# A change to a kernel

A Trainium2 kernel in raw Bass. Each change is traced through the code before it is run; then its result is given, and at the end why.

## The inputs

From the reference program:

~~~python
kernel_name = 'mk_adaln_d1_jaxref_r4_9dfe2f'
~~~

The reference program's inputs, by name, type and shape:

~~~text
L0_attn_x: float32 [4, 512, 512]
L0_attn_wq_down: float32 [512, 192]
L0_attn_wq_up: float32 [192, 2048]
L0_attn_wq_rope: float32 [192, 1024]
L0_attn_wkv_down: float32 [512, 128]
L0_attn_wk_up: float32 [128, 2048]
L0_attn_wv_up: float32 [128, 2048]
L0_attn_wk_rope: float32 [512, 64]
L0_attn_wo: float32 [2048, 512]
L0_ffn_router_w: float32 [16, 512]
L0_ffn_w_gate: float32 [16, 512, 352]
L0_ffn_w_up: float32 [16, 512, 352]
L0_ffn_w_down: float32 [16, 352, 512]
L0_ffn_sh_gate: float32 [512, 1408]
L0_ffn_sh_up: float32 [512, 1408]
L0_ffn_sh_down: float32 [1408, 512]
L0_ffn_sh_gate_w: float32 [512, 1]
L0_c: float32 [4, 512]
L0_wmod: float32 [512, 3072]
~~~

## The kernel

This version passes the check below. Parts that the changes do not touch are left out, as marked.

~~~python
from contextlib import ExitStack
import concourse.bass as bass
from concourse import mybir
F32 = mybir.dt.float32
F32R = mybir.dt.float32r
BF16 = mybir.dt.bfloat16
U32 = mybir.dt.uint32
I32 = mybir.dt.int32
ALU = mybir.AluOpType
ACT = mybir.ActivationFunctionType
AX = mybir.AxisListType
P = 128
B, L, H = 4, 512, 512
NH, HD, RD = 16, 128, 64
QR, KVR = 192, 128
E, TOPK, IM, ISH = 16, 4, 352, 1408
N = B * L
KC = H // P
TT = L // P
NT = N // P
QX = QR - P
SCALE = 1.0 / float(HD + RD) ** 0.5
EPS = 1e-5
MASKED = -1e30
NMOD = 6
HG = 4
NG = NH // HG
# ... lines 28 to 30 left out
RW = E + 1
TS = 256
TILES = N * TOPK // TS + E
CHUNKS = TILES * TS // P
IC = [(0, 128), (128, 128), (256, 96)]
NI = len(IC)
WIDTH = [max(256, (i + 1) * P) for i in range(TT)]
def r32(ap):
    return ap.bitcast(F32)
# ... lines 40 to 43 left out
def hold(eng, sem, value, passed):
    eng.wait_ge(sem, value)
    eng.sem_inc(passed, 1)
def setup_block(nc, t, d):
    with ExitStack() as ctx:
        def sb(name, shape, dt=F32):
            return ctx.enter_context(nc.sbuf_tensor(name, shape, dt))
        def sem(name):
            return ctx.enter_context(nc.semaphore(name))
# ... lines 53 to 59 left out
        mod_rows = sb("mod_rows", [B, 4, H])
# ... lines 61 to 72 left out
        ps = ctx.enter_context(nc.psum_tensor("ps_setup", [P, 8, 512], F32))
# ... lines 74 to 80 left out
        wo_loaded = [sem(f"wo_loaded{quarter}") for quarter in range(NG)]
# ... lines 82 to 110 left out
        def load_wo(sp, quarter):
            first = quarter * HG
            sp.dma_start(wo[:, first % (2 * HG):first % (2 * HG) + HG, :],
                         d["wo"].rearrange("(h p) n -> p h n", p=HD)[:, first:first + HG, :]).then_inc(
                wo_loaded[quarter], 16)
        @block.sync
        def _(sp):
            sp.dma_start(c_row[:, :], d["c"]).then_inc(c_loaded, 16)
            sp.dma_start(t["ident"][:, :], d["ident"]).then_inc(consts_loaded, 16)
# ... lines 120 to 127 left out
            for h in range(NH):
# ... lines 129 to 131 left out
                sp.dma_start(r32(d["head_w"][h]), r32(head_w[:, h % 2, :, :].rearrange("p s c -> p (s c)"))).then_inc(
# ... lines 133 to 136 left out
            for par in range(2):
                sp.wait_ge(head_stored[par], 16 * NH // 2)
# ... lines 139 to 157 left out
        def _(act):
# ... lines 159 to 171 left out
            for dst, src, at, width in pieces:
                act.dma_start(down_raw[:, :, dst:dst + width], src[:, :, at:at + width]).then_inc(down_loaded, 16)
            act.dma_start(rw_row[0:E, :], d["router_w"]).then_inc(router_loaded, 16)
            act.dma_start(rw_row[E:RW, :], d["sh_gate_w"].rearrange("n a -> a n")).then_inc(router_loaded, 16)
            for name in ("rope_q", "rope_kc", "rope_ks"):
                act.dma_start(t[name][:, :], d[name]).then_inc(tables_loaded, 16)
            for h in range(NH):
# ... lines 179 to 182 left out
                nc.scalar.activation(head_w[:, h % 2, 2, :], ps[:, M_PS[h % 2], P:2 * P], ACT.Copy).then_inc(m_hi, 1)
                act.wait_ge(o_mm, h + 1)
                nc.scalar.activation(t["wo_hi"][:, h, :], ps[:, O_PS[h % 2], :], ACT.Copy).then_inc(o_hi, 1)
# ... lines 186 to 191 left out
            act.dma_start(d["mod_rows"], mod_rows[:, :, :]).then_inc(gates_stored, 16)
            act.wait_ge(gates_stored, 16)
        def turn(pe, h):
            if h % (NH // 2) == 0:
                pe.wait_ge(up_loaded[h // (NH // 2)], 64)
            if h >= 2:
                pe.wait_ge(turned_copied, h - 1)
            cols = slice(h * HD, (h + 1) * HD)
            bank = T_PS[h % 2]
            ident = t["ident"]
            nc.tensor.transpose(ps[:, bank, 0:P], wq_up[:, cols], ident[:, :])
            nc.tensor.transpose(ps[:, bank, P:P + QX], wq_up1[:, cols], ident[0:QX, 0:QX])
            nc.tensor.transpose(ps[:, bank, P + QX:2 * P], wq_up1[:, cols], ident[0:QX, 0:QX])
            nc.tensor.transpose(ps[:, bank, 2 * P:3 * P], wk_up[:, cols], ident[:, :])
            nc.tensor.transpose(ps[:, bank, 3 * P:4 * P], wv_up[:, cols], ident[:, :]).then_inc(turned, 1)
        @block.tensor
        def _(pe):
# ... lines 209 to 215 left out
            for h in range(NH):
# ... lines 217 to 226 left out
                if h % HG == 0:
                    pe.wait_ge(wo_loaded[h // HG], 16)
# ... lines 229 to 253 left out
        def split_products(dve, h):
            dve.wait_ge(m_hi, h + 1)
            nc.vector.tensor_tensor(head_w[:, h % 2, 1, :], ps[:, M_PS[h % 2], 0:P], r32(head_w[:, h % 2, 0, :]),
                                    ALU.subtract).then_inc(m_lo, 1)
            nc.vector.tensor_tensor(head_w[QX:P, h % 2, 2, :], ps[QX:P, M_PS[h % 2], P:2 * P],
                                    r32(head_w[QX:P, h % 2, 2, :]), ALU.subtract).then_inc(m_lo, 1)
            dve.wait_ge(rope_hi, h + 1)
            for half in range(2):
                out = slice(half * RD, (half + 1) * RD)
                nc.vector.tensor_tensor(head_w[QX:P, h % 2, 5, out], wqr1[QX:P, h * RD:(h + 1) * RD],
                                        r32(head_w[QX:P, h % 2, 5, out]), ALU.subtract).then_inc(rope1_lo, 1)
            dve.wait_ge(o_hi, h + 1)
            nc.vector.tensor_tensor(t["wo_lo"][:, h, :], ps[:, O_PS[h % 2], :], r32(t["wo_hi"][:, h, :]),
                                    ALU.subtract).then_inc(o_lo, 1)
        def take_mod(dve, j):
# ... lines 269 to 275 left out
            if kind < 2:
                nc.vector.tensor_scalar_add(mod_rows[:, 2 + kind, :], ps[0:B, C_PS, :], float(kind)).then_inc(
# ... lines 278 to 281 left out
            nc.vector.scalar_tensor_tensor(gate_abs[:, :], gate_row[:, :], -1.0, gate_row[:, :],
                                           ALU.mult, ALU.max).then_inc(gate_step, 1)
            nc.vector.tensor_scalar(gate_sgn[:, :], gate_row[:, :], 0.0, 2.0, ALU.is_ge,
                                    ALU.mult).then_inc(gate_step, 1)
# ... lines 286 to 288 left out
            nc.vector.scalar_tensor_tensor(mod_rows[:, half, :], gate_sgn[:, :], -1.0, gate_abs[:, :],
                                           ALU.add, ALU.mult).then_inc(gates_ready, 1)
        @block.vector
        def _(dve):
# ... lines 293 to 296 left out
            nc.vector.reciprocal(c_silu[:, :], c_silu[:, :]).then_inc(c_step, 1)
            dve.wait_ge(c_step, 2)
            nc.vector.tensor_tensor(c_silu[:, :], c_row[:, :], c_silu[:, :], ALU.mult).then_inc(c_step, 1)
            dve.wait_ge(consts_loaded, 32)
            nc.vector.tensor_copy(t["mask"][:, :], mask_f[:, :]).then_inc(mask_ready, 1)
            nc.vector.tensor_copy(t["ident_b"][:, :], t["ident"][:, :]).then_inc(mask_ready, 1)
# ... lines 303 to 305 left out
            for h in range(NH):
# ... lines 307 to 314 left out
                if h == NMOD + 1:
                    dve.wait_ge(router_mm, 1)
                    nc.vector.tensor_copy(t["router_T"][:, :, :].rearrange("p k e -> p (k e)"),
                                          ps[:, R_PS, 0:KC * RW]).then_inc(router_ready, 1)
# ... lines 319 to 322 left out
                if 2 <= h <= KC + 1:
                    dve.wait_ge(down_hi, h - 1)
                    nc.vector.tensor_tensor(t["down_lo"][:, h - 2, :], down_raw[:, h - 2, :],
                                            r32(t["down_hi"][:, h - 2, :]), ALU.subtract).then_inc(down_lo, 1)
            split_products(dve, NH - 1)
def attention_block(nc, t, d):
    with ExitStack() as ctx:
        def sb(name, shape, dt=F32):
            return ctx.enter_context(nc.sbuf_tensor(name, shape, dt))
        def sem(name):
            return ctx.enter_context(nc.semaphore(name))
# ... lines 334 to 345 stand in the diff
        q0_hi = sb("q0_hi", [P, L], F32R)
        q0_lo = sb("q0_lo", [P, L], F32R)
        q1_hi2 = sb("q1_hi2", [P, L], F32R)
        q1_lo = sb("q1_lo", [QX, L], F32R)
        kv_hi = sb("kv_hi", [P, L], F32R)
        kv_lo = sb("kv_lo", [P, L], F32R)
        kr_hi = sb("kr_hi", [P, L], F32R)
        kr_lo = sb("kr_lo", [P, L], F32R)
        v_hi = sb("v_hi", [P, TT, KVR], F32R)
        v_lo = sb("v_lo", [P, TT, KVR], F32R)
        head_w = sb("head_w_in", [P, 2, SLOTS, P], F32R)
        qc_hi = sb("qc_hi", [P, 2, L], F32R)
        qc_lo = sb("qc_lo", [P, 2, L], F32R)
        qr_full = sb("qr_full", [P, L])
        qr_hi = sb("qr_hi", [P, 2, L], F32R)
        qr_lo = sb("qr_lo", [P, 2, L], F32R)
        mx = sb("mx", [P, 2, TT])
        nmx = sb("nmx", [P, 2, TT])
        sums = sb("sums", [P, 2, TT])
        rsum = sb("rsum", [P, 2, TT])
        pt_hi = sb("pt_hi", [P, TT, L], F32R)
        pt_lo = sb("pt_lo", [P, TT, L], F32R)
        gated = sb("gated", [P, 2, H])
        ps = ctx.enter_context(nc.psum_tensor("ps_attn", [P, 8, 512], F32))
        QC, QRP, S0, PT, CT = 0, 1, 2, 6, 7
        PROJ = [0, 1, 6, 7, 2]
        x_loaded = sem("x_loaded")
        ga_loaded = sem("ga_loaded")
        head_loaded = [sem(f"head_loaded{par}") for par in range(2)]
        x1_stored = sem("x1_stored")
        h2_stored = sem("h2_stored")
        mod_loaded = sem("mod_loaded")
        scaled_ready = sem("scaled_ready")
# ... lines 379 to 385 stand in the diff
        mod_ready = sem("mod_ready")
        full_ready = sem("full_ready")
        h_hi_ready = sem("h_hi_ready")
        h_lo_ready = sem("h_lo_ready")
        proj_mm = sem("proj_mm")
        lat_hi = sem("lat_hi")
        lat_lo = sem("lat_lo")
        kv_full_ready = sem("kv_full_ready")
        kr_parts = sem("kr_parts")
        kr_full_ready = sem("kr_full_ready")
# ... lines 396 to 402 stand in the diff
        qr_hi_ready = sem("qr_hi_ready")
        qr_lo_ready = sem("qr_lo_ready")
        qc_hi_ready = sem("qc_hi_ready")
        qc_lo_ready = sem("qc_lo_ready")
        scores_mm = sem("scores_mm")
        mx_ready = sem("mx_ready")
        nmx_ready = sem("nmx_ready")
        exp_done = sem("exp_done")
# ... lines 411 to 414 left out
        pt_lo_ready = sem("pt_lo_ready")
        ctx_mm = sem("ctx_mm")
        ctx_hi_ready = sem("ctx_hi_ready")
        ctx_lo_ready = sem("ctx_lo_ready")
        out_mm = sem("out_mm")
        gated_ready = sem("gated_ready")
# ... lines 421 to 427 stand in the diff
                for semaphore in seeded:
                    pool.sem_inc(semaphore, 1)
        def after(eng, semaphore, n):
            eng.wait_ge(semaphore, n + 1)
        block = ctx.enter_context(nc.Block())
        def steps(eng, b, step):
            step(b, 0, 0, first=True)
            with eng.Fori(0, NG - 1) as g:
                for j in range(1, HG + 1):
                    step(b, g * HG + j, j)
            for j in range(1, HG + 1):
                step(b, (NG - 1) * HG + j, j, last=(j >= HG - 1), tail=(j == HG))
        def at_head(b, k):
# ... lines 441 to 470 stand in the diff
                for part, ready, name in ((h_hi, h_hi_ready, "h2_hi"), (h_lo, h_lo_ready, "h2_lo")):
# ... lines 472 to 477 stand in the diff
        def _(pool):
# ... lines 479 to 485 stand in the diff
            def rope_low(b, k, par):
                n = at_head(b, k)
                pool.wait_ge(qr_hi_ready, n + 1)
                nc.gpsimd.tensor_tensor(qr_lo[:, par, :], qr_full[:, :], r32(qr_hi[:, par, :]),
                                        ALU.subtract).then_inc(qr_lo_ready, 1)
# ... lines 491 to 497 stand in the diff
                        nc.gpsimd.tensor_tensor(xt[:, tile, :], xt[:, tile, :], gated[:, tile % 2, :],
                                                ALU.add).then_inc(x_added, 1)
            with pool.Fori(0, B) as b:
                after(pool, h2_stored, b * 48)
                h_lows(b * 2)
                pool.wait_ge(kr_parts, b * 2 + 2)
                nc.gpsimd.tensor_tensor(full[:, 3, :], full[:, 1, :], full[:, 2, :], ALU.add).then_inc(
                    kr_full_ready, 1)
                pool.wait_ge(lat_hi, b * 5 + 5)
                nc.gpsimd.tensor_tensor(kr_lo[:, :], full[:, 3, :], r32(kr_hi[:, :]), ALU.subtract).then_inc(
                    kr_lo_ready, 1)
                rope_low(b, 0, 0)
# ... lines 510 to 526 stand in the diff
            def probs_high(b, k, i):
                done = at_head(b, k) * TT
                act.wait_ge(probs_T, done + (i + 1))
                if i == 0:
                    after(act, ctx_mm, at_head(b, k))
                nc.scalar.activation(pt_hi[:, 0:i + 1, i * P:(i + 1) * P],
                                     ps[:, PT, 0:(i + 1) * P].rearrange("p (k q) -> p k q", q=P),
                                     ACT.Copy).then_inc(pt_hi_ready, 1)
            def exps(b, k, par, i):
                act.wait_ge(nmx_ready, at_head(b, k) * TT + (i + 1))
                nc.scalar.activation(probs[:, par, i, 0:(i + 1) * P], ps[:, S0 + i, 0:(i + 1) * P], ACT.Exp,
                                     bias=nmx[:, par, i:i + 1], scale=SCALE,
                                     accum_out=sums[:, par, i:i + 1]).then_inc(exp_done, 1)
            def step(b, k, j, first=False, last=False, tail=False):
                for i in range(TT):
# ... lines 542 to 545 left out
                    if not tail:
                        exps(b, k, j % 2, i)
                if not first:
                    after(act, ctx_mm, at_head(b, k))
                    if j == 1:
                        after(act, out_mm, at_head(b, k) - 1)
# ... lines 552 to 558 stand in the diff
                act.wait_ge(v_T, b + 1)
                nc.scalar.activation(v_hi[:, :, :].rearrange("p t c -> p (t c)"), ps[:, 3, :], ACT.Copy).then_inc(
                    lat_hi, 1)
                act.wait_ge(kr_full_ready, b + 1)
# ... lines 563 to 578 stand in the diff
                for bank, slot, mm, free in ((QRP, 3, qr_mm, qr_full_ready), (QC, 0, qc_mm, qc_lo_ready)):
                    after(pe, free, n)
                    three(nc, ps[:, bank, :], head_w[:, par, slot, :], head_w[:, par, slot + 1, :], q0_hi[:, :],
                          q0_lo[:, :], True, False)
                    nc.tensor.matmul(ps[:, bank, :], head_w[:, par, slot + 2, :], q1_hi2[:, :], start=False,
# ... lines 584 to 586 left out
            def score(b, k, par, i, first):
                n = at_head(b, k)
                if i == 0:
                    after(pe, qc_lo_ready, n + 1)
                    after(pe, qr_lo_ready, n + 1)
                after(pe, exp_done, n * TT if first else n * TT + (i + 1 - TT))
                out = ps[:, S0 + i, 0:WIDTH[i]]
                q, keys = slice(i * P, (i + 1) * P), slice(0, WIDTH[i])
                three(nc, out, qc_hi[:, par, q], qc_lo[:, par, q], kv_hi[:, keys], kv_lo[:, keys], True, False)
                nc.tensor.matmul(ps[:, S0 + i, i * P:(i + 1) * P], t["ident_b"][:, :], t["mask"][:, :], start=False,
                                 stop=False, skip_group_check=True)
                three(nc, out, qr_hi[:, par, q], qr_lo[:, par, q], kr_hi[:, keys], kr_lo[:, keys], False,
                      True).then_inc(scores_mm, 1)
            def turn_probs(b, k, par, i, after_out=False):
                n = at_head(b, k)
                pe.wait_ge(probs_ready, n * TT + (i + 1))
                after(pe, pt_lo_ready, n * TT + i)
                if after_out:
                    after(pe, gated_ready, n)
                for c in range(i + 1):
                    last = nc.tensor.transpose(ps[:, PT, c * P:(c + 1) * P], probs[:, par, i, c * P:(c + 1) * P],
                                               t["ident"][:, :])
                last.then_inc(probs_T, 1)
            def context(b, k):
                n = at_head(b, k)
                after(pe, pt_lo_ready, n * TT + TT)
# ... lines 613 to 619 left out
                nc.tensor.matmul(ps[:, CT, :], v_lo[:, 0, :], pt_hi[:, 0, :], start=False,
                                 stop=True).then_inc(ctx_mm, 1)
            def project_out(b, k):
                n = at_head(b, k)
                after(pe, ctx_lo_ready, n)
                for tile in range(TT):
                    bank = PT + tile % 2
                    if tile >= 2:
                        after(pe, gated_ready, n - HG + (tile - 1))
                    for j in range(HG):
                        q = slice(tile * P, (tile + 1) * P)
                        head = bass.ds(k + (j - HG), 1) if not isinstance(k, int) else slice(k + j - HG, k + j - HG + 1)
# ... lines 632 to 634 left out
                        last = nc.tensor.matmul(ps[:, bank, :], ctx_lo[:, j, q], w_hi, start=False,
                                                stop=(j == HG - 1))
                    last.then_inc(out_mm, 1)
            def step(b, k, j, first=False, last=False, tail=False):
                for i in range(TT):
# ... lines 640 to 643 left out
                    if not tail:
                        score(b, k, j % 2, i, first)
                if not first:
                    context(b, k - 1)
                if j == HG:
# ... lines 649 to 655 stand in the diff
                    cols = slice(m * P, (m + 1) * P)
                    for c in range(KC):
                        last = three(nc, ps[:, bank, :], t["down_hi"][:, c, cols], t["down_lo"][:, c, cols],
                                     h_hi[:, c, :], h_lo[:, c, :], c == 0, c == KC - 1)
                    last.then_inc(proj_mm, 1)
                pe.wait_ge(kv_full_ready, b + 1)
                for i in range(TT):
                    last = nc.tensor.transpose(ps[:, 3, i * P:(i + 1) * P], full[:, 0, i * P:(i + 1) * P],
                                               t["ident"][:, :])
                last.then_inc(v_T, 1)
                pe.wait_ge(lat_lo, b * 4 + 2)
                queries(b, 0, 0)
# ... lines 668 to 675 stand in the diff
                    for c in range(KC):
# ... lines 677 to 704 stand in the diff
                        nc.vector.tensor_copy(full[:, c, :], ps[:, S0 + c, :]).then_inc(full_ready, 1)
# ... lines 706 to 711 stand in the diff
                n = at_head(b, k)
                dve.wait_ge(qr_mm, n + 1)
                after(dve, qr_lo_ready, n)
                nc.vector.tensor_tensor(qr_full[:, :], ps[:, QRP, :], t["rope_q"][:, :], ALU.mult).then_inc(
                    qr_full_ready, 1)
                after(dve, qr_full_ready, n + 1)
                nc.vector.tensor_copy(qr_hi[:, par, :], qr_full[:, :]).then_inc(qr_hi_ready, 1)
                dve.wait_ge(qc_hi_ready, n + 1)
                low(qc_lo[:, par, :], ps[:, QC, :], qc_hi[:, par, :], qc_lo_ready)
            def probs_low(b, k, i):
                dve.wait_ge(pt_hi_ready, at_head(b, k) * TT + (i + 1))
                out = (slice(None), slice(0, i + 1), slice(i * P, (i + 1) * P))
                low(pt_lo[out], ps[:, PT, 0:(i + 1) * P].rearrange("p (k q) -> p k q", q=P), pt_hi[out],
                    pt_lo_ready)
            def maxima(b, k, par, i):
                done = at_head(b, k) * TT
                dve.wait_ge(scores_mm, done + (i + 1))
                nc.vector.reduce_max(mx[:, par, i:i + 1], ps[:, S0 + i, 0:(i + 1) * P], AX.X).then_inc(mx_ready, 1)
                dve.wait_ge(mx_ready, done + (i + 1))
                nc.vector.tensor_scalar(nmx[:, par, i:i + 1], mx[:, par, i:i + 1], -SCALE, None,
                                        ALU.mult).then_inc(nmx_ready, 1)
            def normalize(b, k, par, i):
                done = at_head(b, k) * TT
                after(dve, exp_done, done + (i + 1))
                nc.vector.reciprocal(rsum[:, par, i:i + 1], sums[:, par, i:i + 1]).then_inc(rsum_ready, 1)
                dve.wait_ge(rsum_ready, done + (i + 1))
                nc.vector.tensor_scalar(probs[:, par, i, 0:(i + 1) * P], probs[:, par, i, 0:(i + 1) * P],
                                        rsum[:, par, i:i + 1], None, ALU.mult).then_inc(probs_ready, 1)
            def step(b, k, j, first=False, last=False, tail=False):
                for i in range(TT):
# ... lines 742 to 745 left out
                    if not tail:
# ... lines 747 to 749 left out
                if not tail:
                    normalize(b, k, j % 2, TT - 1)
                if not first:
                    dve.wait_ge(ctx_hi_ready, at_head(b, k))
                    low(ctx_lo[:, j - 1, :], ps[:, CT, :], ctx_hi[:, j - 1, :], ctx_lo_ready)
                if j == HG:
                    for tile in range(TT):
                        done = at_head(b, k) - HG + tile
                        after(dve, out_mm, done + 1)
                        if tile >= 2:
# ... lines 760 to 771 stand in the diff
                low(q1_lo[:, :], ps[0:QX, 1, :], q1_hi2[0:QX, :], lat_lo)
                dve.wait_ge(lat_hi, b * 5 + 3)
                nc.vector.tensor_copy(full[:, 0, :], ps[:, 6, :]).then_inc(kv_full_ready, 1)
                low(kv_lo[:, :], ps[:, 6, :], kv_hi[:, :], lat_lo)
                dve.wait_ge(proj_mm, b * 5 + 5)
                nc.vector.tensor_tensor(full[:, 1, :], ps[:, 7, :], t["rope_kc"][:, :], ALU.mult).then_inc(kr_parts, 1)
                nc.vector.tensor_tensor(full[:, 2, :], ps[:, 2, :], t["rope_ks"][:, :], ALU.mult).then_inc(kr_parts, 1)
                dve.wait_ge(lat_hi, b * 5 + 4)
# ... lines 780 to 792 stand in the diff
            return outer.enter_context(nc.sbuf_tensor(name, shape, dt))
        t = {"logits": sb("logits", [P, NT, RW])}
        with ExitStack() as attn:
            def sa(name, shape, dt=F32):
                t[name] = attn.enter_context(nc.sbuf_tensor(name, shape, dt))
            sa("ident", [P, P])
            sa("ident_b", [P, P], BF16)
            sa("mask", [P, P], BF16)
            sa("eps", [P, 1])
            sa("rope_q", [P, L])
            sa("rope_kc", [P, L])
            sa("rope_ks", [P, L])
            sa("mod", [P, B, 2 * KC])
            sa("router_T", [P, KC, RW])
            sa("down_hi", [P, KC, DOWN], F32R)
            sa("down_lo", [P, KC, DOWN], F32R)
            sa("wo_hi", [P, NH, H], F32R)
            sa("wo_lo", [P, NH, H], F32R)
# ... lines 811 to 813 left out
def shape_constants():
# ... lines 815 to 818 left out
    return {
        "ident": np.eye(P, dtype=np.float32),
        "expert_ids": np.tile(np.arange(E, dtype=np.float32), (P, 1)),
        "before": np.tile(np.tril(np.ones((E, E), np.float32), -1).reshape(1, -1), (P, 1)),
# ... lines 823 to 828 left out
        "mask": np.triu(np.full((P, P), MASKED, np.float32), 1),
# ... lines 830 to 833 left out
def route_block(nc, t, d):
    with ExitStack() as ctx:
        def sb(name, shape, dt=F32):
            return ctx.enter_context(nc.sbuf_tensor(name, shape, dt))
        def sem(name):
            return ctx.enter_context(nc.semaphore(name))
        expert_ids = sb("expert_ids", [P, E])
        before = sb("before", [P, E, E])
# ... lines 842 to 850 left out
        top = sb("top", [P, NT, 8])
# ... lines 852 to 867 left out
        ps = ctx.enter_context(nc.psum_tensor("ps_route", [P, 2, 512], F32))
# ... lines 869 to 893 left out
        def _(act):
            nc.scalar.activation(t["shared_weight"][:, :], t["logits"][:, :, E], ACT.Exp, scale=-1.0).then_inc(
# ... lines 896 to 906 left out
        def _(dve):
            done = [0]
            def step(ins):
                done[0] += 1
                ins.then_inc(step_done, 1)
                dve.wait_ge(step_done, done[0])
            def wide(ap, n=E):
                return ap.unsqueeze(2).to_broadcast([P, NT, n])
            logits = t["logits"][:, :, 0:E]
            step(nc.vector.tensor_reduce(top_logit[:, :], logits, AX.X, ALU.max))
            nc.vector.tensor_tensor(probs[:, :, :], logits, wide(top_logit[:, :]), ALU.subtract).then_inc(
# ... lines 918 to 940 left out
            nc.vector.tensor_tensor(member[:, :, :], member[:, :, :], chosen[:, 3, :, :], ALU.add).then_inc(
# ... lines 942 to 976 left out
def shared_block(nc, t, d):
    with ExitStack() as ctx:
        def sb(name, shape, dt=F32):
            return ctx.enter_context(nc.sbuf_tensor(name, shape, dt))
        def sem(name):
            return ctx.enter_context(nc.semaphore(name))
        acc = t["acc"]
        h_hi = sb("h2_hi", [P, KC, N], F32R)
        h_lo = sb("h2_lo", [P, KC, N], F32R)
# ... lines 986 to 995 left out
        ps = ctx.enter_context(nc.psum_tensor("ps_shared", [P, 8, 512], F32))
# ... lines 997 to 1011 left out
        def _(sp):
# ... lines 1013 to 1018 left out
            for part, name in ((h_hi, "h2_hi"), (h_lo, "h2_lo")):
                for b in range(B):
                    cols = slice(b * L, (b + 1) * L)
                    sp.dma_start(r32(part[:, :, cols]), r32(d[name][:, :, cols].rearrange("c p n -> p c n"))).then_inc(
# ... lines 1023 to 1026 left out
        def _(pool):
# ... lines 1028 to 1032 left out
            for s in range(NS):
# ... lines 1034 to 1040 left out
                nc.gpsimd.tensor_tensor(dn_lo[:, par, :, :], dn_raw[:, :, :], r32(dn_hi[:, par, :, :]),
                                        ALU.subtract).then_inc(w_lo_ready, 1)
                for tb in range(B):
                    for i, (_, rows) in enumerate(IC):
                        m = (s * B + tb) * NI + i
                        pool.wait_ge(act_hi_ready, m + 1)
                        nc.gpsimd.tensor_tensor(act_lo[0:rows, i, :], act_full[0:rows, m % 2, :],
                                                r32(act_hi[0:rows, i, :]), ALU.subtract).then_inc(act_lo_ready, 1)
# ... lines 1049 to 1052 left out
        def _(act):
            for m in range(NS * B * NI):
                i, (_, rows) = m % NI, IC[m % NI]
                act.wait_ge(up_mm, m + 1)
                nc.scalar.activation(silu[0:rows, m % 2, :], ps[0:rows, 2 * (m % 2), :], ACT.Silu).then_inc(
# ... lines 1058 to 1061 left out
                nc.scalar.activation(act_hi[0:rows, i, :], act_full[0:rows, m % 2, :], ACT.Copy).then_inc(
# ... lines 1063 to 1093 left out
        def _(dve):
            for s in range(NS):
# ... lines 1096 to 1103 left out
                for tb in range(B):
                    for i, (_, rows) in enumerate(IC):
# ... lines 1106 to 1109 left out
                        nc.vector.tensor_tensor(act_full[0:rows, m % 2, :], silu[0:rows, m % 2, :],
                                                ps[0:rows, 2 * (m % 2) + 1, :], ALU.mult).then_inc(act_full_ready, 1)
                    for i in range(TT):
                        tile = tb * TT + i
                        done = s * B * TT + tile
                        dve.wait_ge(down_mm, done + 1)
                        weight = t["shared_weight"][:, tile:tile + 1]
                        if s == 0:
                            nc.vector.tensor_scalar(acc[:, tile, :], ps[:, Y + i, :], weight, None,
                                                    ALU.mult).then_inc(y_added, 1)
                        else:
                            dve.wait_ge(y_added, done - B * TT + 1)
                            nc.vector.scalar_tensor_tensor(acc[:, tile, :], ps[:, Y + i, :], weight, acc[:, tile, :],
                                                           ALU.mult, ALU.add).then_inc(y_added, 1)
def routed_block(nc, t, d):
    with ExitStack() as ctx:
        def sb(name, shape, dt=F32):
            return ctx.enter_context(nc.sbuf_tensor(name, shape, dt))
        def sem(name):
            return ctx.enter_context(nc.semaphore(name))
        S = TS // P
        table = sb("table_in", [P, 2 * CHUNKS], I32)
        ident = sb("ident_moe", [P, P])
# ... lines 1133 to 1135 left out
        h_hi = sb("h_tile_hi", [P, KC, TS], F32R)
        h_lo = sb("h_tile_lo", [P, KC, TS], F32R)
# ... lines 1138 to 1148 left out
        ps = ctx.enter_context(nc.psum_tensor("ps_routed", [P, 8, 512], F32))
# ... lines 1150 to 1161 left out
        h_hi_ready = sem("h_tile_hi_ready")
        h_lo_ready = sem("h_tile_lo_ready")
# ... lines 1164 to 1170 left out
        passed = {name: sem(f"passed2_{name}") for name in ("sp", "pool")}
        seeded = (gu_lo_ready, dn_lo_ready, turned, h_lo_ready, act_full_ready, act_lo_ready, down_mm,
                  y_ready, *y_stored)
        with nc.Block() as seeds:
            @seeds.gpsimd
            def _(pool):
                for semaphore in seeded:
                    pool.sem_inc(semaphore, 2)
        def after(eng, semaphore, n):
            eng.wait_ge(semaphore, n + 2)
# ... lines 1181 to 1190 left out
        def _(sp):
            sp.dma_start(table[:, :], d["table"].rearrange("(p c) a -> p (c a)", p=P)).then_inc(table_loaded, 16)
            sp.dma_start(ident[:, :], d["ident"]).then_inc(table_loaded, 16)
# ... lines 1194 to 1204 left out
        def _(pool):
            def gather(j, par):
# ... lines 1207 to 1212 left out
                for s in range(S):
                    nc.gpsimd.indirect_dma_start(
                        rows_in[:, par, s, :], None, d["h2_rows"],
                        bass.IndirectOffsetOnAxis(ap=index[:, par, 2 * s:2 * s + 1], axis=0)).then_inc(gathered[par], 16)
            def gu_low(j, par, c):
                pool.wait_ge(gu_hi_ready, j * KC + (c + 1))
                ins = nc.gpsimd.tensor_tensor(gu_lo[:, par, c, :], gu_raw[:, par, c, :], r32(gu_hi[:, par, c, :]),
                                              ALU.subtract)
                if c == KC - 1:
                    ins.then_inc(gu_lo_ready, 1)
            def act_low(j, i):
                rows = IC[i][1]
                pool.wait_ge(act_hi_ready, j * NI + (i + 1))
                nc.gpsimd.tensor_tensor(act_lo[0:rows, i, :], act_full[0:rows, i, :], r32(act_hi[0:rows, i, :]),
                                        ALU.subtract).then_inc(act_lo_ready, 1)
# ... lines 1228 to 1242 left out
        def _(act):
            def h_high(j):
                for half in range(2):
                    act.wait_ge(turned, j + (1 + 2))
                    nc.scalar.activation(h_hi[:, 2 * half:2 * half + 2, :].rearrange("p c n -> p (c n)"),
                                         ps[:, T + half, :], ACT.Copy).then_inc(h_hi_ready, 1)
            def body(j, par, ending=False, last=False):
                for i, (_, rows) in enumerate(IC):
                    act.wait_ge(up_mm, j * NI + (i + 1))
                    nc.scalar.activation(silu[0:rows, i % 2, :], ps[0:rows, U + i, 0:TS], ACT.Silu).then_inc(
                        silu_ready, 1)
                    act.wait_ge(act_full_ready, j * NI + (i + 1 + 2))
                    nc.scalar.activation(act_hi[0:rows, i, :], act_full[0:rows, i, :], ACT.Copy).then_inc(
# ... lines 1256 to 1275 left out
        def _(pe):
            def turn(j, par):
                pe.wait_ge(gathered[par], of_parity(j, par, 16 * S))
                after(pe, h_lo_ready, (j - 1) * 2 + 2)
                for c in range(KC):
                    for s in range(S):
                        at = (c % 2) * TS + s * P
                        last = nc.tensor.transpose(ps[:, T + c // 2, at:at + P],
                                                   rows_in[:, par, s, c * P:(c + 1) * P], ident[:, :])
                last.then_inc(turned, 1)
# ... lines 1286 to 1311 left out
        def _(dve):
# ... lines 1313 to 1317 left out
            def dn_low(j, par):
                dve.wait_ge(dn_hi_ready, j + 1)
                nc.vector.tensor_tensor(dn_lo[:, par, :, :], dn_raw[:, par, :, :], r32(dn_hi[:, par, :, :]),
                                        ALU.subtract).then_inc(dn_lo_ready, 1)
            def h_low(j):
                for half in range(2):
                    dve.wait_ge(h_hi_ready, j * 2 + (half + 1))
                    out = (slice(None), slice(2 * half, 2 * half + 2))
                    nc.vector.tensor_tensor(h_lo[out].rearrange("p c n -> p (c n)"), ps[:, T + half, :],
                                            r32(h_hi[out].rearrange("p c n -> p (c n)")),
                                            ALU.subtract).then_inc(h_lo_ready, 1)
            def activate(j, i):
                rows = IC[i][1]
                dve.wait_ge(silu_ready, j * NI + (i + 1))
                after(dve, act_lo_ready, (j - 1) * NI + (i + 1)) if not isinstance(j, int) or j else None
                nc.vector.tensor_tensor(act_full[0:rows, i, :], silu[0:rows, i % 2, :], ps[0:rows, U + i, TS:2 * TS],
                                        ALU.mult).then_inc(act_full_ready, 1)
# ... lines 1335 to 1358 left out
def combine_block(nc, t, d):
    with ExitStack() as ctx:
        def sb(name, shape, dt=F32):
            return ctx.enter_context(nc.sbuf_tensor(name, shape, dt))
        def sem(name):
            return ctx.enter_context(nc.semaphore(name))
# ... lines 1365 to 1377 left out
        def _(sp):
            for b in range(B):
                sp.dma_start(gb[:, b, :], d["mod_rows"][b:b + 1, 1, :].to_broadcast([P, H])).then_inc(loaded[b], 16)
# ... lines 1381 to 1386 left out
        def _(pool):
            for i in range(NT):
                if i >= R:
                    pool.wait_ge(summed, 5 * (i - R) + 3)
                for k in range(TOPK):
                    nc.gpsimd.indirect_dma_start(
                        yk[:, i % R, k, :], None, d["y"],
                        bass.IndirectOffsetOnAxis(ap=t["slot"][:, i, k:k + 1], axis=0)).then_inc(y_in[i % R], 16)
# ... lines 1395 to 1413 left out
        def sb(name, shape, dt=F32):
            t[name] = ctx.enter_context(nc.sbuf_tensor(name, shape, dt))
# ... lines 1416 to 1467 left out
~~~

## The check

Each version is built for the chip and then run in the instruction-level simulator with its race detector on. The run must end, and the outputs must be finite and agree with the reference within bounds. A version can fail by a data race, a semaphore race, a deadlock, NaN or inf, wrong values, a read of memory that it has not written, or a refusal by the build. The simulator fills memory that was never written with NaN and refuses most reads of bytes that still belong to an earlier tile.

## Change 1, to the kernel above

~~~diff
--- before.py
+++ after.py
@@ -334,12 +334,13 @@
         xt = sb("xt", [P, TT, H])
         probs = sb("probs", [P, 2, TT, L])
         normed, full = probs[:, 1, :, :], probs[:, 0, :, :]
+        xn = sb("xn", [P, TT, H])
+        mod2 = sb("mod2", [P, 2, H])
         ctx_hi = sb("ctx_hi", [P, HG, L], F32R)
         ctx_lo = sb("ctx_lo", [P, HG, L], F32R)
         h_hi, h_lo = ctx_hi, ctx_lo
         stats = sb("stats", [P, TT, 6])
         mv = sb("mv", [P, TT, 2])
-        std = sb("std", [P, TT])
         rstd = sb("rstd", [P, TT])
         mod_b = sb("mod_b", [P, 2 * KC])
         ga_b = sb("ga_b", [P, H])
@@ -379,7 +380,7 @@
         rows_ready = sem("rows_ready")
         stats_ready = sem("stats_ready")
         mv_ready = sem("mv_ready")
-        std_ready = sem("std_ready")
+        xn_loaded = sem("xn_loaded")
         rstd_ready = sem("rstd_ready")
         normed_ready = sem("normed_ready")
         normed_T = sem("normed_T")
@@ -396,7 +397,7 @@
         kr_lo_ready = sem("kr_lo_ready")
         v_T = sem("v_T")
         zeros_ready = sem("zeros_ready")
-        passed = {name: sem(f"passed_{name}") for name in ("sp", "pool", "dve")}
+        passed = {name: sem(f"passed_{name}") for name in ("sp", "pool", "dve", "act")}
         qr_mm = sem("qr_mm")
         qc_mm = sem("qc_mm")
         qr_full_ready = sem("qr_full_ready")
@@ -421,7 +422,7 @@
         x_added = sem("x_added")
         logits_mm = sem("logits_mm")
         logits_ready = sem("logits_ready")
-        seeded = (x1_stored, normed_ready, gated_ready, qc_mm, h2_stored, qr_full_ready, qc_lo_ready, exp_done, pt_lo_ready, ctx_lo_ready, logits_ready, h_lo_ready, qr_lo_ready, ctx_mm, out_mm)
+        seeded = (x1_stored, gated_ready, qc_mm, h2_stored, qr_full_ready, qc_lo_ready, exp_done, pt_lo_ready, ctx_lo_ready, logits_ready, logits_mm, h_lo_ready, qr_lo_ready, ctx_mm, out_mm)
         with nc.Block() as seeds:
             @seeds.gpsimd
             def _(pool):
@@ -441,30 +442,32 @@
             return b * NH + k
         @block.sync
         def _(sp):
-            with sp.Fori(0, B) as b:
-                hold(sp, x1_stored, 1 + b * 16, passed["sp"])
-                hold(sp, normed_ready, 1 + b * (2 * TT), passed["sp"])
-                sp.dma_start(xt[:, :, :], d["x"][bass.ds(b, 1)].rearrange("a (t p) n -> p (a t) n", p=P)).then_inc(
-                    x_loaded, 16)
+            def batch(b, last=False):
                 hold(sp, gated_ready, 1 + b * (NG * TT), passed["sp"])
                 sp.dma_start(ga_b[:, :], d["mod_rows"][bass.ds(b, 1), 0, :].to_broadcast([P, H])).then_inc(ga_loaded, 16)
+                for row in range(2):
+                    sp.dma_start(mod2[:, row, :], d["mod_rows"][bass.ds(b, 1), 2 + row, :].to_broadcast([P, H])
+                                 ).then_inc(mod_loaded, 16)
                 for h in range(2):
                     hold(sp, qc_mm, 1 + at_head(b, 0), passed["sp"])
                     sp.dma_start(r32(head_w[:, h, :, :].rearrange("p s c -> p (s c)")),
                                  r32(d["head_w"][h])).then_inc(head_loaded[h], 16)
+                hold(sp, x1_stored, 1 + b * 16, passed["sp"])
+                sp.dma_start(xt[:, :, :], d["x"][bass.ds(b, 1)].rearrange("a (t p) n -> p (a t) n", p=P)).then_inc(
+                    x_loaded, 16)
                 with sp.Fori(1, NH // 2) as pair:
                     for h in range(2):
                         hold(sp, qc_mm, 1 + at_head(b, pair * 2 + (h - 1)), passed["sp"])
                         sp.dma_start(r32(head_w[:, h, :, :].rearrange("p s c -> p (s c)")),
                                      r32(d["head_w"][bass.ds(pair * 2 + h, 1)].rearrange("a p s -> (a p) s"))
                                      ).then_inc(head_loaded[h], 16)
+                if not last:
+                    hold(sp, normed_T, b * (2 * KC) + KC, passed["sp"])
+                    sp.dma_start(xn[:, :, :], d["x"][bass.ds(b + 1, 1)].rearrange("a (t p) n -> p (a t) n", p=P)
+                                 ).then_inc(xn_loaded, 16)
                 hold(sp, x_added, b * (NG * TT) + NG * TT, passed["sp"])
                 sp.dma_start(d["x1"][bass.ds(b, 1)].rearrange("a (t p) n -> p (a t) n", p=P),
                              xt[:, :, :]).then_inc(x1_stored, 16)
-                sp.dma_start(gated[:, 0, :], d["mod_rows"][bass.ds(b, 1), 2, :].to_broadcast([P, H])).then_inc(
-                    mod_loaded, 16)
-                sp.dma_start(gated[:, 1, :], d["mod_rows"][bass.ds(b, 1), 3, :].to_broadcast([P, H])).then_inc(
-                    mod_loaded, 16)
                 hold(sp, rows_ready, b * TT + TT, passed["sp"])
                 sp.dma_start(d["h2_rows"][bass.ds(b * L, L)].rearrange("(t p) n -> p t n", p=P),
                              normed[:, :, :]).then_inc(h2_stored, 16)
@@ -472,6 +475,10 @@
                     hold(sp, ready, (ready is h_lo_ready) + b * (2 * KC) + 2 * KC, passed["sp"])
                     sp.dma_start(r32(d[name][:, :, bass.ds(b * L, L)].rearrange("c p n -> p c n")),
                                  r32(part[:, :, :])).then_inc(h2_stored, 16)
+            sp.dma_start(xn[:, :, :], d["x"][0].rearrange("(t p) n -> p t n", p=P)).then_inc(xn_loaded, 16)
+            with sp.Fori(0, B - 1) as b:
+                batch(b)
+            batch(B - 1, last=True)
             after(sp, x1_stored, 16 * B)
             after(sp, h2_stored, 48 * B)
         @block.gpsimd
@@ -479,7 +486,7 @@
             nc.gpsimd.memset(r32(pt_hi[:, TT - 1, (TT - 2) * P:(TT - 1) * P]), 0.0).then_inc(zeros_ready, 1)
             nc.gpsimd.memset(r32(pt_lo[:, TT - 1, (TT - 2) * P:(TT - 1) * P]), 0.0).then_inc(zeros_ready, 1)
             def h_lows(r):
-                for c in range(KC):
+                for c in range(1, KC, 2):
                     pool.wait_ge(h_hi_ready, r * KC + (c + 1))
                     nc.gpsimd.tensor_tensor(h_lo[:, c, :], full[:, c, :], r32(h_hi[:, c, :]),
                                             ALU.subtract).then_inc(h_lo_ready, 1)
@@ -491,7 +498,7 @@
             def step(b, k, j, first=False, last=False, tail=False):
                 if not last:
                     rope_low(b, k + 1, (j + 1) % 2)
-                if j == HG:
+                if j == HG and not tail:
                     for tile in range(TT):
                         done = at_head(b, k) - HG + tile
                         after(pool, gated_ready, done + 1)
@@ -510,17 +517,16 @@
                 steps(pool, b, step)
                 for i in range(TT):
                     pool.wait_ge(scaled_ready, b * TT + (i + 1))
-                    nc.gpsimd.tensor_tensor(normed[:, i, :], normed[:, i, :], gated[:, 0, :], ALU.add).then_inc(
+                    nc.gpsimd.tensor_tensor(normed[:, i, :], normed[:, i, :], mod2[:, 0, :], ALU.add).then_inc(
                         rows_ready, 1)
                 h_lows(b * 2 + 1)
         @block.scalar
         def _(act):
-            def norm(r):
-                act.wait_ge(mv_ready, r * TT + TT)
-                nc.scalar.activation(std[:, :], mv[:, :, 1], ACT.Sqrt, bias=t["eps"][:, :]).then_inc(std_ready, 1)
+            def h_highs(r, second):
                 for c in range(KC):
-                    act.wait_ge(full_ready, r * KC + (c + 1))
-                    nc.scalar.activation(h_hi[:, c, :], full[:, c, :], ACT.Copy).then_inc(h_hi_ready, 1)
+                    act.wait_ge(normed_T if second else full_ready, r * KC + (c + 1))
+                    nc.scalar.activation(h_hi[:, c, :], ps[:, S0 + c, :] if second else full[:, c, :],
+                                         ACT.Copy).then_inc(h_hi_ready, 1)
             def query_high(b, k, par):
                 after(act, qc_mm, at_head(b, k) + 1)
                 nc.scalar.activation(qc_hi[:, par, :], ps[:, QC, :], ACT.Copy).then_inc(qc_hi_ready, 1)
@@ -552,7 +558,7 @@
                     nc.scalar.activation(ctx_hi[:, j - 1, :], ps[:, CT, :], ACT.Copy).then_inc(ctx_hi_ready, 1)
             with act.Fori(0, B) as b:
                 after(act, h2_stored, b * 48)
-                norm(b * 2)
+                h_highs(b * 2, False)
                 for m, (out, bank) in enumerate(((q0_hi[:, :], 0), (q1_hi2[:, :], 1), (kv_hi[:, :], 6))):
                     act.wait_ge(proj_mm, b * 5 + (m + 1))
                     nc.scalar.activation(out, ps[:, bank, :], ACT.Copy).then_inc(lat_hi, 1)
@@ -563,16 +569,18 @@
                 nc.scalar.activation(kr_hi[:, :], full[:, 3, :], ACT.Copy).then_inc(lat_hi, 1)
                 query_high(b, 0, 0)
                 steps(act, b, step)
-                norm(b * 2 + 1)
+                h_highs(b * 2 + 1, True)
+                hold(act, logits_mm, 1 + b + 1, passed["act"])
+                nc.scalar.activation(t["logits"][:, bass.ds(b * TT, TT), :].rearrange("p t e -> p (t e)"),
+                                     ps[:, PT, 0:TT * RW], ACT.Copy).then_inc(logits_ready, 1)
         @block.tensor
         def _(pe):
-            def turn_normed(r):
-                after(pe, normed_ready, r * TT + TT)
+            def turn(rows, i):
                 for c in range(KC):
-                    for i in range(TT):
-                        last = nc.tensor.transpose(ps[:, S0 + c, i * P:(i + 1) * P], normed[:, i, c * P:(c + 1) * P],
-                                                   t["ident"][:, :])
-                    last.then_inc(normed_T, 1)
+                    ins = nc.tensor.transpose(ps[:, S0 + c, i * P:(i + 1) * P], rows[:, i, c * P:(c + 1) * P],
+                                              t["ident"][:, :])
+                    if i == TT - 1:
+                        ins.then_inc(normed_T, 1)
             def queries(b, k, par):
                 n = at_head(b, k)
                 pe.wait_ge(head_loaded[par], n * 8 + (16 - 8 * par))
@@ -649,7 +657,9 @@
                     project_out(b, k)
             pe.wait_ge(zeros_ready, 2)
             with pe.Fori(0, B) as b:
-                turn_normed(b * 2)
+                for i in range(TT):
+                    pe.wait_ge(normed_ready, b * (2 * TT) + (i + 1))
+                    turn(xn, i)
                 after(pe, h_lo_ready, b * (2 * KC) + KC)
                 after(pe, logits_ready, b)
                 for m, bank in enumerate(PROJ):
@@ -668,8 +678,9 @@
                 pe.wait_ge(lat_lo, b * 4 + 4)
                 pe.wait_ge(kr_lo_ready, b + 1)
                 steps(pe, b, step)
-                pe.wait_ge(rows_ready, b * TT + TT)
-                turn_normed(b * 2 + 1)
+                for i in range(TT):
+                    pe.wait_ge(rows_ready, b * TT + (i + 1))
+                    turn(normed, i)
                 pe.wait_ge(full_ready, b * (2 * KC) + 2 * KC)
                 after(pe, gated_ready, b * (NG * TT) + NG * TT)
                 for i in range(TT):
@@ -677,28 +688,26 @@
                         last = nc.tensor.matmul(ps[:, PT, i * RW:(i + 1) * RW], full[:, c, i * P:(i + 1) * P],
                                                 t["router_T"][:, c, :], start=(c == 0), stop=(c == KC - 1))
                 last.then_inc(logits_mm, 1)
+                pe.wait_ge(h_hi_ready, b * (2 * KC) + 2 * KC)
         @block.vector
         def _(dve):
-            def norm(b, r, second):
-                for i in range(TT):
-                    nc.vector.bn_stats(stats[:, i, :], xt[:, i, :]).then_inc(stats_ready, 1)
-                for i in range(TT):
-                    hold(dve, stats_ready, r * TT + (i + 1), passed["dve"])
-                    nc.vector.bn_aggr(mv[:, i, :], stats[:, i, :]).then_inc(mv_ready, 1)
-                dve.wait_ge(std_ready, r + 1)
-                nc.vector.reciprocal(rstd[:, :], std[:, :]).then_inc(rstd_ready, 1)
-                dve.wait_ge(rstd_ready, r + 1)
-                dve.wait_ge(mv_ready, r * TT + TT)
-                for i in range(TT):
-                    nc.vector.tensor_scalar(normed[:, i, :], xt[:, i, :], mv[:, i, 0:1], rstd[:, i:i + 1],
-                                            ALU.subtract, ALU.mult).then_inc(normed_ready, 1)
+            def statistics(src, n, i):
+                nc.vector.bn_stats(stats[:, i, :], src[:, i, :]).then_inc(stats_ready, 1)
+                hold(dve, stats_ready, n + (i + 1), passed["dve"])
+                nc.vector.bn_aggr(mv[:, i, :], stats[:, i, :]).then_inc(mv_ready, 1)
+            def normalize_rows(out, src, n, i):
+                dve.wait_ge(mv_ready, n + (i + 1))
+                nc.vector.tensor_scalar(rstd[:, i:i + 1], mv[:, i, 1:2], EPS, -0.5, ALU.add, ALU.pow).then_inc(
+                    rstd_ready, 1)
+                dve.wait_ge(rstd_ready, n + (i + 1))
+                nc.vector.tensor_scalar(out[:, i, :], src[:, i, :], mv[:, i, 0:1], rstd[:, i:i + 1],
+                                        ALU.subtract, ALU.mult).then_inc(normed_ready, 1)
+            def h_low(r, c):
+                dve.wait_ge(h_hi_ready, r * KC + (c + 1))
+                nc.vector.tensor_tensor(h_lo[:, c, :], full[:, c, :], r32(h_hi[:, c, :]), ALU.subtract).then_inc(
+                    h_lo_ready, 1)
+            def take_turned(r, second):
                 after(dve, h_lo_ready, r * KC)
-                if second:
-                    dve.wait_ge(mod_loaded, b * 32 + 32)
-                    for i in range(TT):
-                        dve.wait_ge(normed_ready, r * TT + (i + 1 + 1))
-                        nc.vector.tensor_tensor(normed[:, i, :], normed[:, i, :], gated[:, 1, :], ALU.mult).then_inc(
-                            scaled_ready, 1)
                 for c in range(KC):
                     dve.wait_ge(normed_T, r * KC + (c + 1))
                     if second:
@@ -706,6 +715,19 @@
                     else:
                         nc.vector.tensor_scalar(full[:, c, :], ps[:, S0 + c, :], mod_b[:, KC + c:KC + c + 1],
                                                 mod_b[:, c:c + 1], ALU.mult, ALU.add).then_inc(full_ready, 1)
+                    if c % 2 == 1:
+                        h_low(r, c - 1)
+            def finish_rows(b, tile):
+                n, done = (b * 2 + 1) * TT, (b * NH + NH) - HG + tile
+                after(dve, gated_ready, done + 1)
+                nc.vector.tensor_tensor(xt[:, tile, :], xt[:, tile, :], gated[:, tile % 2, :], ALU.add).then_inc(
+                    x_added, 1)
+                dve.wait_ge(x_added, done + 1)
+                statistics(xt, n, tile)
+                normalize_rows(normed, xt, n, tile)
+                dve.wait_ge(normed_ready, n + (tile + 1))
+                nc.vector.tensor_tensor(normed[:, tile, :], normed[:, tile, :], mod2[:, 1, :], ALU.mult).then_inc(
+                    scaled_ready, 1)
             def low(out, bank, hi, ready):
                 nc.vector.tensor_tensor(out, bank, r32(hi), ALU.subtract).then_inc(ready, 1)
             def query_rope(b, k, par):
@@ -760,12 +782,20 @@
                             dve.wait_ge(x_added, done - 1)
                         nc.vector.tensor_tensor(gated[:, tile % 2, :], ps[:, PT + tile % 2, :], ga_b[:, :],
                                                 ALU.mult).then_inc(gated_ready, 1)
+                        if tail:
+                            finish_rows(b, tile)
             with dve.Fori(0, B) as b:
                 nc.vector.tensor_copy(mod_b[:, :], t["mod"][:, bass.ds(b, 1), :].rearrange("p a k -> p (a k)")
                                       ).then_inc(mod_ready, 1)
                 dve.wait_ge(mod_ready, b + 1)
-                dve.wait_ge(x_loaded, b * 16 + 16)
-                norm(b, b * 2, False)
+                dve.wait_ge(xn_loaded, b * 16 + 16)
+                for i in range(TT):
+                    statistics(xn, b * (2 * TT), i)
+                for i in range(TT):
+                    normalize_rows(xn, xn, b * (2 * TT), i)
+                after(dve, logits_mm, b)
+                after(dve, h2_stored, b * 48)
+                take_turned(b * 2, False)
                 dve.wait_ge(lat_hi, b * 5 + 1)
                 low(q0_lo[:, :], ps[:, 0, :], q0_hi[:, :], lat_lo)
                 dve.wait_ge(lat_hi, b * 5 + 2)
@@ -780,13 +810,11 @@
                 low(v_lo[:, :, :].rearrange("p t c -> p (t c)"), ps[:, 3, :], v_hi[:, :, :].rearrange("p t c -> p (t c)"),
                     lat_lo)
                 dve.wait_ge(ga_loaded, b * 16 + 16)
+                dve.wait_ge(mod_loaded, b * 32 + 32)
+                dve.wait_ge(x_loaded, b * 16 + 16)
                 query_rope(b, 0, 0)
                 steps(dve, b, step)
-                dve.wait_ge(x_added, b * (NG * TT) + NG * TT)
-                norm(b, b * 2 + 1, True)
-                dve.wait_ge(logits_mm, b + 1)
-                nc.vector.tensor_copy(t["logits"][:, bass.ds(b * TT, TT), :].rearrange("p t e -> p (t e)"),
-                                      ps[:, PT, 0:TT * RW]).then_inc(logits_ready, 1)
+                take_turned(b * 2 + 1, True)
 def block_kernel(nc, d):
     with ExitStack() as outer:
         def sb(name, shape, dt=F32):
~~~

### Trace

**1. The hunks in order.**
- Declarations: `xn` [P,TT,H] and `mod2` [P,2,H] appear and `std` goes. `full` is still `probs[:, 0]` and `normed` is still `probs[:, 1]`.
- Semaphores: `std_ready` becomes `xn_loaded`, and `passed` gains "act". `normed_ready` leaves `seeded` and `logits_mm` joins it.
- sync: the body becomes `batch(b, last)`, run for b=0..2 in a loop and then for 3. `xn` is prefetched, `mod2` is loaded early, and the `xt` load moves after the first `head_w` loads.
- gpsimd: `h_lows` does c=1,3 only, the tail's xt add is dropped, and the shift comes from `mod2[:, 0]`.
- scalar: `norm` becomes `h_highs(r, second)`, reading PSUM banks 2..5 in the second round. The logits copy moves here.
- tensor: `turn(rows, i)` goes row by row, with a closing wait on `h_hi_ready`.
- vector: per-row statistics, `pow` for rstd, `h_low` for c=0,2, `take_turned`, and `finish_rows` in the tail.

**2. Loads of `xn`.** The first load is issued before the loop, giving `xn_loaded` 16. DVE waits for `b * 16 + 16`, so 16 at b=0 and 64 at b=3. The load for batch b+1 sits behind `hold(sp, normed_T, b * (2 * KC) + KC, ...)`: 4 at b=0, 20 at b=2. `normed_T` is incremented on the row-3 transposes, and matmuls complete in program order, so at 4 every transpose of `xn` has read it. DVE's own accesses precede those. The loop ends at b=2, so `bass.ds(b + 1, 1)` reaches index 3 at most. This closes.

**3. `mod2` and `xt` rewritten for the next batch.** Does the next batch overwrite `mod2[:, 1]` while DVE scales a late row? The previous pass of sync has already held on `rows_ready, b * TT + TT`. Each of those adds waited on `scaled_ready`, so both `mod2` rows have been read, and so has `xt`. The `xt` load also holds `x1_stored`. Gpsimd's read of `xt` follows `gated_ready`, which DVE increments only after its `x_loaded` wait.

**4. Counts of the new vector code.** For b=0 the first round has n=0 and the tail has n=4. `stats_ready`, `mv_ready`, `rstd_ready` and `normed_ready` each rise once per row, so row 0 of the tail waits for 5 in each. PE waits `normed_ready` 1..4, then 9..12 in batch 1, which agrees with the seed's removal. `rstd` is a [P,1] output read as a pointer scalar after its own wait. The Trainium skill does not say whether `pow` is offered; the operands themselves are SBUF fp32.

**5. `x_added` with two incrementers.** Gpsimd gives 12 per batch and DVE gives 4 in the tail. The add at tail tile 0 needs gpsimd's third-group adds finished. Gpsimd runs `rope_low` for heads 14 and 15 after those adds, and `query_rope` for head 15 waits `after(dve, qr_lo_ready, n)`. The counter is therefore at 12 before DVE adds, and the wait for 13 can be met only by DVE's own increment.

**6. `normed` written in the tail.** It aliases `probs[:, 1]`, the buffer of head 15 (j=3, parity 1). `finish_rows` runs after the `out_mm` wait, and PE issued head 15's probability transposes before that projection. Those reads have completed.

**7. PSUM banks 2..5 between rounds.** The first-round transposes of batch b+1 wait on `normed_ready`, which DVE increments after its second-round copies. Act's reads of those banks are covered by the new `pe.wait_ge(h_hi_ready, b * (2 * KC) + 2 * KC)`. Bank 6 is protected by `after(pe, logits_ready, b)`, with the act copy incrementing it.

**8. The split `h_lo`, first round.** Act waits `full_ready, r * KC + (c + 1)` and then writes `h_hi[:, c, :]` from `full`. Gpsimd waits `h_hi_ready` and reads `full[:, c]`, so DVE's write of `full[:, c]` is ordered through act. Each round gives 4 increments of `h_lo_ready`, and every wait asks for a complete round (seed + 4, seed + 8).

**9. The split `h_lo`, second round.** What now orders DVE's write of `full[:, 1]` with gpsimd's read? DVE waits `normed_T` for 6 at b=0 and issues `nc.vector.tensor_copy(full[:, c, :], ps[:, S0 + c, :])`, incrementing `full_ready`. Act now runs `act.wait_ge(normed_T if second else full_ready, r * KC + (c + 1))`, so it also waits on `normed_T` for 6. It reads PSUM directly and increments `h_hi_ready` to 6. Gpsimd then runs `pool.wait_ge(h_hi_ready, r * KC + (c + 1))`, passes at 6, and reads `full[:, c, :]`.

No link from `full_ready` to gpsimd remains. The earlier waits in gpsimd's program are on `scaled_ready`, which DVE increments before `take_turned(b * 2 + 1, True)`. The write and the read of `full[:, 1]` are therefore unordered, and so are those of `full[:, 3]`. Gpsimd could subtract against stale probabilities of an earlier head. Those bytes were written before, so NaN is not the expected sign.

**10. Neighbours of that change.** `h_low(r, c - 1)` on DVE has the same loss. In the second round `full[:, 0]` is written and read on DVE with only the `h_hi_ready` wait, which no longer implies the write's completion; one DVE instruction lies between. Separately, act's copy and DVE's copy of bank `S0 + c` both start on the same `normed_T` value, with no semaphore between them. The Trainium skill's PSUM page counts ScalarE and VectorE reads of one bank and quadrant at once as a collision.

**11. Remaining places.** Act's second-round write of `h_hi` (aliasing `ctx_hi`) follows `normed_T`, hence the projection matmuls. `take_turned(b * 2, False)` waits `logits_mm` and `h2_stored` before rewriting `full`. No cycle of waits appears: `project_out` asks only for `ctx_lo_ready` and for gated tiles, which DVE produces in order.

**12. Weighing.** The missing order between DVE's copy into `full[:, 1]` and gpsimd's read is present in every schedule of batch 0, so a detector that works from semaphore order should report it. The unordered bank reads point to the same class. Wrong values could follow only if the run went on past that. The forecast is a data race.

Verdict before the run: it fails with a data race (chance of passing: 4 in 100).

### Result

The version was refused by the build.

~~~text
AssertionError: ran out of SBUF while allocating tensor gated (dt.float32[128, 2, 512]); need 4096B, have 1056B (base=228288, top=229344)
  line 1493, in kernel: block_kernel(nc, d)
  line 840, in block_kernel: attention_block(nc, t, d)
  line 369, in attention_block: gated = sb("gated", [P, 2, H])
  line 331, in sb: return ctx.enter_context(nc.sbuf_tensor(name, shape, dt))
~~~

## Trying a fix

At `gated = sb("gated", [P, 2, H])` the tensor needs 4096 B per partition and 1056 B remain between 228288 and 229344: 3040 B short. The change adds `xn`, 4 * 512 * 4 = 8192 B, and `mod2`, 4096 B; dropping `std` returns almost nothing. A repair must free 3040 B. `mod2` is needed only in the tail, where `q0_hi` and `q0_lo`, 2048 B each, are dead once head 15's queries have finished. Placing its rows there keeps the `xn` prefetch and leaves `gated` free; the loads must then follow `qc_mm`, and the `mod_loaded` wait must move into `finish_rows`. Steps 9 and 10 also hold: making act wait on `full_ready` in both rounds restores the lost order and separates the bank reads.

~~~diff
--- before.py
+++ after.py
@@ -336,5 +336,4 @@
         normed, full = probs[:, 1, :, :], probs[:, 0, :, :]
         xn = sb("xn", [P, TT, H])
-        mod2 = sb("mod2", [P, 2, H])
         ctx_hi = sb("ctx_hi", [P, HG, L], F32R)
         ctx_lo = sb("ctx_lo", [P, HG, L], F32R)
@@ -347,4 +346,5 @@
         q0_hi = sb("q0_hi", [P, L], F32R)
         q0_lo = sb("q0_lo", [P, L], F32R)
+        mod2 = (r32(q0_hi[:, :]), r32(q0_lo[:, :]))
         q1_hi2 = sb("q1_hi2", [P, L], F32R)
         q1_lo = sb("q1_lo", [QX, L], F32R)
@@ -446,7 +446,4 @@
                 hold(sp, gated_ready, 1 + b * (NG * TT), passed["sp"])
                 sp.dma_start(ga_b[:, :], d["mod_rows"][bass.ds(b, 1), 0, :].to_broadcast([P, H])).then_inc(ga_loaded, 16)
-                for row in range(2):
-                    sp.dma_start(mod2[:, row, :], d["mod_rows"][bass.ds(b, 1), 2 + row, :].to_broadcast([P, H])
-                                 ).then_inc(mod_loaded, 16)
                 for h in range(2):
                     hold(sp, qc_mm, 1 + at_head(b, 0), passed["sp"])
@@ -462,4 +459,8 @@
                                      r32(d["head_w"][bass.ds(pair * 2 + h, 1)].rearrange("a p s -> (a p) s"))
                                      ).then_inc(head_loaded[h], 16)
+                hold(sp, qc_mm, 1 + at_head(b, NH), passed["sp"])
+                for row in range(2):
+                    sp.dma_start(mod2[row], d["mod_rows"][bass.ds(b, 1), 2 + row, :].to_broadcast([P, H])
+                                 ).then_inc(mod_loaded, 16)
                 if not last:
                     hold(sp, normed_T, b * (2 * KC) + KC, passed["sp"])
@@ -518,5 +519,5 @@
                 for i in range(TT):
                     pool.wait_ge(scaled_ready, b * TT + (i + 1))
-                    nc.gpsimd.tensor_tensor(normed[:, i, :], normed[:, i, :], mod2[:, 0, :], ALU.add).then_inc(
+                    nc.gpsimd.tensor_tensor(normed[:, i, :], normed[:, i, :], mod2[0], ALU.add).then_inc(
                         rows_ready, 1)
                 h_lows(b * 2 + 1)
@@ -525,5 +526,5 @@
             def h_highs(r, second):
                 for c in range(KC):
-                    act.wait_ge(normed_T if second else full_ready, r * KC + (c + 1))
+                    act.wait_ge(full_ready, r * KC + (c + 1))
                     nc.scalar.activation(h_hi[:, c, :], ps[:, S0 + c, :] if second else full[:, c, :],
                                          ACT.Copy).then_inc(h_hi_ready, 1)
@@ -727,5 +728,6 @@
                 normalize_rows(normed, xt, n, tile)
                 dve.wait_ge(normed_ready, n + (tile + 1))
-                nc.vector.tensor_tensor(normed[:, tile, :], normed[:, tile, :], mod2[:, 1, :], ALU.mult).then_inc(
+                dve.wait_ge(mod_loaded, b * 32 + 32)
+                nc.vector.tensor_tensor(normed[:, tile, :], normed[:, tile, :], mod2[1], ALU.mult).then_inc(
                     scaled_ready, 1)
             def low(out, bank, hi, ready):
@@ -811,5 +813,4 @@
                     lat_lo)
                 dve.wait_ge(ga_loaded, b * 16 + 16)
-                dve.wait_ge(mod_loaded, b * 32 + 32)
                 dve.wait_ge(x_loaded, b * 16 + 16)
                 query_rope(b, 0, 0)
~~~

`gated` now starts at 224192 and ends at 228288, within 229344. The loads follow every read of the latents; the next batch rewrites those only after `rows_ready` has reached PE and `proj_mm` has released act. The hold on `qc_mm` needs nothing from the tail, so no cycle forms. Waiting on `full_ready` closes steps 9 and 10. What remains is a count or an order in the large change that the refusal hid, or a refusal of `pow`. A pass is more likely than not. Chance of passing: 70 in 100.

The patched version was refused by the build.

~~~text
DOES NOT COMPILE: (TensorScalarPtr: I-2899)Source Kernel "kernel:"File "kernel.py",line 701 [INTERNAL_ERROR] [NCC_IXCG864] ISA check failed
 6# 0x000055E59915059B in bin/walrus_driver
[cut]
~~~

### A second try, on top of the first

The space fault is gone and another that it hid now shows. Codegen refuses a `TensorScalarPtr` at line 701: an ISA check failed, and the rest is cut. Recounting from the hunk header, with the first patch's net shift of one line, 701 is the `tensor_scalar` in `normalize_rows` with `ALU.add, ALU.pow`. Its [P, 1] SBUF fp32 operands resemble those of the accepted `nmx` instruction, whose operation is a multiply; the new element is `ALU.pow`, so the refusal most likely concerns it. A repair must form 1/sqrt(variance + eps) otherwise. The removed code did so with an activation `Sqrt` biased by `t["eps"]` and a `reciprocal`. Doing both per row keeps the row pipeline. It needs `std`, 16 B of data, and `std_ready` again.

~~~diff
--- before.py
+++ after.py
@@ -341,4 +341,5 @@
         stats = sb("stats", [P, TT, 6])
         mv = sb("mv", [P, TT, 2])
+        std = sb("std", [P, TT])
         rstd = sb("rstd", [P, TT])
         mod_b = sb("mod_b", [P, 2 * KC])
@@ -382,4 +383,5 @@
         mv_ready = sem("mv_ready")
         xn_loaded = sem("xn_loaded")
+        std_ready = sem("std_ready")
         rstd_ready = sem("rstd_ready")
         normed_ready = sem("normed_ready")
@@ -524,4 +526,9 @@
         @block.scalar
         def _(act):
+            def deviations(r):
+                for i in range(TT):
+                    act.wait_ge(mv_ready, r * TT + (i + 1))
+                    nc.scalar.activation(std[:, i:i + 1], mv[:, i, 1:2], ACT.Sqrt, bias=t["eps"][:, :]).then_inc(
+                        std_ready, 1)
             def h_highs(r, second):
                 for c in range(KC):
@@ -559,4 +566,5 @@
                     nc.scalar.activation(ctx_hi[:, j - 1, :], ps[:, CT, :], ACT.Copy).then_inc(ctx_hi_ready, 1)
             with act.Fori(0, B) as b:
+                deviations(b * 2)
                 after(act, h2_stored, b * 48)
                 h_highs(b * 2, False)
@@ -571,4 +579,5 @@
                 query_high(b, 0, 0)
                 steps(act, b, step)
+                deviations(b * 2 + 1)
                 h_highs(b * 2 + 1, True)
                 hold(act, logits_mm, 1 + b + 1, passed["act"])
@@ -699,6 +708,6 @@
             def normalize_rows(out, src, n, i):
                 dve.wait_ge(mv_ready, n + (i + 1))
-                nc.vector.tensor_scalar(rstd[:, i:i + 1], mv[:, i, 1:2], EPS, -0.5, ALU.add, ALU.pow).then_inc(
-                    rstd_ready, 1)
+                dve.wait_ge(std_ready, n + (i + 1))
+                nc.vector.reciprocal(rstd[:, i:i + 1], std[:, i:i + 1]).then_inc(rstd_ready, 1)
                 dve.wait_ge(rstd_ready, n + (i + 1))
                 nc.vector.tensor_scalar(out[:, i, :], src[:, i, :], mv[:, i, 0:1], rstd[:, i:i + 1],
~~~

Every operation now used has a printed precedent in the kernel. Act reaches the tail's square roots after its last `ctx_hi` copy, before `h_highs`, so row by row DVE waits for act and act for `mv_ready`, without a cycle. `std_ready` rises by 4 a round and matches `n + (i + 1)`. The space left, 1056 B, holds `std`. No run has yet reached the simulator, so a hidden race in the large change is the main risk; a pass is likely. Chance of passing: 76 in 100.

The patched version passed the check.

The run confirms both cures together: the rows fit in dead `q0_hi` and `q0_lo`, and the build accepts `Sqrt` plus `reciprocal` for `ALU.pow`. The patched version was not run on a chip. The `full_ready` hunk was never tested alone, and the `qc_mm` hold rests on an increment in a left-out line. Given up are the early `mod2` load, act's start on `normed_T`, and the vector-only rstd.

## Why change 1 failed

Capacity decides first: the Trainium skill's SBUF page gives 224 KiB per partition, about 208 KiB usable after the descriptor scratch, and every tensor live in the block counts against it. Before the change the two modulation rows were loaded into `gated`, so they had no bytes of their own, and there was no `xn`.

The second rule is that the build must accept each instruction's operation, whatever its operands. The cut message names only a `TensorScalarPtr` at line 701, not the operation, so that `ALU.pow` itself was refused is inferred; the run shows that the build accepts the kernel once that instruction is replaced. Before the change `std` came from an activation.

On a chip. The build refuses this version, so no program exists and nothing reaches a chip.

The trace in hindsight. No step formed the space total. Step 1 listed the new tensors without bytes, and their growth was taken to fit.

The printed shapes suffice. `down_hi` must hold five 128-column blocks (`PROJ` has five banks), so at least 640 columns, and `head_w` is read up to slot 5, so at least six slots. With those minimum sizes, the outer tensors take 94676 B, the attention tensors before `gated` take 117040 B, and `gated` takes 4096 B. That is 215812 B against about 208 KiB, over before any padding.

Step 4 left open whether `pow` is offered and went on after looking at the operands alone. That open question most likely became the second refusal.

Step 12 ranked a race first, but a build refusal comes before any schedule. The missing order in steps 9 and 10 does follow from the printed code, though no run showed it. In the patched version act waits on `full_ready` in both rounds, which orders the `h_lo` readers and puts act's read of each `S0 + c` bank after DVE's.

To carry over. When a change adds SBUF tensors of several KiB to a block whose shapes are printed, add up all live tensors in bytes against the usable 208 KiB per partition before tracing semaphores, taking lower bounds from the indices where a size is not printed; and count an operation with no precedent in the kernel as a build risk.
